# A change to a kernel

A Trainium2 kernel in raw Bass. Each change is traced through the code before it is run; then its result is given, and at the end why.

## The inputs

From the reference program:

~~~python
kernel_name = 'mk_adj_resnorm_d1_adj_r2_33b9d9'
_drawn_inputs = setup_inputs
def setup_inputs(seed: int=0):
    np.random.seed(seed)
    _w = jnp.asarray
    def _rec_inputs():
        import jax
        import jax.numpy as jnp
        _gk = jax.random.key(seed)
        x = -0.0001538 + 1 * jax.random.normal(jax.random.fold_in(_gk, 1), (16, 512, 384), jnp.float32)
        _a = jax.random.bernoulli(jax.random.fold_in(_gk, 2), 0.03125, (16, 512, 512))
        _a = jnp.logical_or(_a, jnp.swapaxes(_a, -1, -2))
        _a = jnp.logical_or(_a, jnp.eye(512, dtype=bool))
        _af = _a.astype(jnp.float32)
        _af = _af * jax.random.uniform(jax.random.fold_in(_gk, 3), (16, 512, 512), jnp.float32, 0.05, 4.42607)
        adj = _af
        return (x, adj)
    x, adj = _rec_inputs()
    def _L0_gnn_setup():
        import jax, jax.numpy as jnp
        import numpy as np
        NUM_HEADS = 12
        HIDDEN = 384
        HEAD = HIDDEN // NUM_HEADS
        SCALE = HIDDEN ** (-0.5)
        key = jax.random.key(seed)
        ks = jax.random.split(key, 8)
        B, N = (16, 256)
        std = HIDDEN ** (-0.5)
        return {'x': jax.random.normal(ks[0], (B, N, HIDDEN), dtype=jnp.float32), 'encoding_bias': jax.random.normal(ks[1], (B, N, N), dtype=jnp.float32), 'Wq': jax.random.normal(ks[2], (HIDDEN, HIDDEN), dtype=jnp.float32) * std, 'Wk': jax.random.normal(ks[3], (HIDDEN, HIDDEN), dtype=jnp.float32) * std, 'Wv': jax.random.normal(ks[4], (HIDDEN, HIDDEN), dtype=jnp.float32) * std, 'bv': jax.random.normal(ks[5], (HIDDEN,), dtype=jnp.float32) * 0.01, 'Wo': jax.random.normal(ks[6], (HIDDEN, HIDDEN), dtype=jnp.float32) * std, 'bo': jax.random.normal(ks[7], (HIDDEN,), dtype=jnp.float32) * 0.01}
    _L0_gnn_all = _L0_gnn_setup()
    _L0_gnn_in = {k: v for k, v in _L0_gnn_all.items() if k in ('Wq', 'Wk', 'Wv', 'bv', 'Wo', 'bo')}
    del _L0_gnn_all
    return {'x': x, 'adj': adj, 'L0_gnn_Wq': _L0_gnn_in['Wq'], 'L0_gnn_Wk': _L0_gnn_in['Wk'], 'L0_gnn_Wv': _L0_gnn_in['Wv'], 'L0_gnn_bv': _L0_gnn_in['bv'], 'L0_gnn_Wo': _L0_gnn_in['Wo'], 'L0_gnn_bo': _L0_gnn_in['bo']}
def setup_inputs(seed=0):
    import zlib
    import numpy as np
    out = dict(_drawn_inputs(seed))
    spreads = {}
    factors = {'L0_gnn_bv': 5.148, 'L0_gnn_bo': 5.682}
    for name, (base, spread) in spreads.items():
        noise = np.random.default_rng([zlib.crc32(name.encode()), seed]).standard_normal(out[name].shape)
        drawn = base * np.exp(spread * noise) if base else spread * noise
        out[name] = jnp.asarray(drawn.astype(out[name].dtype))
    for name, factor in factors.items():
        out[name] = (out[name] * factor).astype(out[name].dtype)
    return out
~~~

## The kernel

This version passes the check below. Parts that the changes do not touch are left out, as marked.

~~~python
from contextlib import ExitStack
import concourse.bass as bass
from concourse import mybir
F32 = mybir.dt.float32
F32R = mybir.dt.float32r
ALU = mybir.AluOpType
ACT = mybir.ActivationFunctionType
AX = mybir.AxisListType
B, N, D = 16, 512, 384
HEADS = 12
HD = D // HEADS
P = 128
SCALE = float(D) ** -0.5
EPS = 1e-5
BIG = 3.0e38
G = D // P
A = P // HD
NT = N // P
HALVES = 2
PER_HALF = NT // HALVES
UNITS = G * HALVES * A * PER_HALF
UNITS_G = UNITS // G
UNITS_H = UNITS_G // HALVES
NHALF = G * HALVES
HN = N // HALVES
BLOCKS = 3
STACK_DMAS = BLOCKS * 2 * A
SLOTS = 3
# ... lines 29 to 47 stand in the diff
    return not (first and rel < 0) and not (last and rel > 0)
def unit(u):
    g, r = divmod(u, UNITS_G)
# ... lines 51 to 71 stand in the diff
        engine.wait_ge(semaphore, count)
def wait_apart(engine, semaphore, count, carried, met):
    count = worked_out(engine, count)
    engine.wait_ge(carried, met)
    engine.wait_ge(semaphore, count)
def worked_out(engine, count):
    return count if isinstance(count, int) else engine.to_reg(count)
def vector_evacs(b, u):
    return b * len(VECTOR_UNITS) + sum(v <= u for v in VECTOR_UNITS) - (
        sum(v > UNITS + u for v in VECTOR_UNITS) if u < 0 else 0)
def scalar_evacs(b, u):
    scalar_units = [v for v in range(UNITS) if v not in VECTOR_UNITS]
    return b * len(scalar_units) + sum(v <= u for v in scalar_units) - (
        sum(v > UNITS + u for v in scalar_units) if u < 0 else 0)
def build(nc, x, adj, wq, wk, wv, bv, wo, bo, out):
    with ExitStack() as ctx:
        def sb(name, shape, dt=F32):
            return ctx.enter_context(nc.sbuf_tensor(name, shape, dt))
        def bank(name):
            return ctx.enter_context(nc.psum_tensor(name, [P, N], F32))
# ... lines 92 to 95 left out
        bv_rows, bo_rows = sb("bv_rows", [P, D]), sb("bo_rows", [P, D])
        w_hi, w_lo = sb("w_hi", [P, 4, G, D], F32R), sb("w_lo", [P, 4, G, D], F32R)
        x_rows = sb("x_rows", [P, NT, D])
        resid = sb("resid", [P, NT, D])
        xt_hi, xt_lo = sb("xt_hi", [P, G, N], F32R), sb("xt_lo", [P, G, N], F32R)
        kt_hi, kt_lo = sb("kt_hi", [P, 2, N], F32R), sb("kt_lo", [P, 2, N], F32R)
        qt_hi, qt_lo = sb("qt_hi", [P, 2, N], F32R), sb("qt_lo", [P, 2, N], F32R)
        k_stack = sb("k_stack", [BLOCKS * HD, G, A, N], F32R)
        q_stack = sb("q_stack", [BLOCKS * HD, G, A, N], F32R)
        adj_rows = sb("adj_rows", [P, NT, N])
        v_rows = sb("v_rows", [P, NT, D])
        neg_a = sb("neg_a", [P, SLOTS, N])
        p_rows = sb("p_rows", [P, SLOTS, N])
        pt = sb("pt", [P, 2, A * NT * HN])
        o_cols = sb("o_cols", [P, N])
        ot_hi, ot_lo = sb("ot_hi", [P, G, N], F32R), sb("ot_lo", [P, G, N], F32R)
        y = sb("y", [P, 2, D])
        neg_max, row_sum = sb("neg_max", [P, UNITS]), sb("row_sum", [P, UNITS])
        k_sum = sb("k_sum", [P, G])
        k_sum_heads = sb("k_sum_heads", [P, P], F32R)
        lin_next, lin = sb("lin_next", [P, UNITS]), sb("lin", [P, UNITS])
        adj_sum = sb("adj_sum", [P, NT])
# ... lines 118 to 120 left out
        recip_heads = sb("recip_heads", [P, UNITS_G, HD])
# ... lines 122 to 125 left out
        o_bank = bank("o_bank")
        chunk_banks = [bank(f"chunk_bank{i}") for i in range(BANKS)]
        w_loaded, bias_loaded, x_loaded, resid_loaded = map(sem, ("w_loaded", "bias_loaded", "x_loaded", "resid_loaded"))
        adj_loaded = [sem(f"adj_loaded{t}") for t in range(NT)]
        stack_loaded = [sem(f"stack_loaded{g}") for g in range(G)]
        stored = [sem(f"stored{i}") for i in range(2)]
        ident_ready, mask_cleared, mask_ready = sem("ident_ready"), sem("mask_cleared"), sem("mask_ready")
        w_turned, w_hi_ready, w_lo_ready = sem("w_turned"), sem("w_hi_ready"), sem("w_lo_ready")
        x_turned, x_hi_ready, x_lo_ready = sem("x_turned"), sem("x_hi_ready"), sem("x_lo_ready")
        kq_done, kq_hi_ready, kq_lo_ready = sem("kq_done"), sem("kq_hi_ready"), sem("kq_lo_ready")
        k_sum_ready, lin_done, lin_read = sem("k_sum_ready"), sem("lin_done"), sem("lin_read")
        v_done, v_ready = sem("v_done"), sem("v_ready")
        scores_done, max_done, exp_done = sem("scores_done"), sem("max_done"), sem("exp_done")
        turned, pt_by_vector, pt_by_scalar = sem("turned"), sem("pt_by_vector"), sem("pt_by_scalar")
        pv_done, adj_summed, lin_moved, stats = sem("pv_done"), sem("adj_summed"), sem("lin_moved"), sem("stats")
        recip_ready, r_done, r_ready = sem("recip_ready"), sem("r_done"), sem("r_ready")
        o_ready, o_hi_ready, o_lo_ready = sem("o_ready"), sem("o_hi_ready"), sem("o_lo_ready")
        norm_scalars = sem("norm_scalars")
        proj_done, norm_step, y_ready, resid_ready = sem("proj_done"), sem("norm_step"), sem("y_ready"), sem("resid_ready")
# ... lines 145 to 154 stand in the diff
                return u, 0
            return (None, 0) if last else (u - UNITS, 1)
        block = ctx.enter_context(nc.Block())
        def bodies(engine, body, last_part):
            body(0, True, False)
            with engine.Fori(1, B - 1) as b:
                body(b, False, False)
            body(B - 1, False, True)
            last_part()
        @block.sync
        def _(sp):
            def load_x(b):
                wait(sp, x_turned, G * b)
                sp.dma_start(x_rows[:, :, :], x[bass.ds(b, 1)].rearrange("o (t p) d -> p (o t) d", p=P)).then_inc(x_loaded, 16)
            def load_adj(b, t):
                sp.dma_start(adj_rows[:, t, :], adj[bass.ds(b, 1), t * P:(t + 1) * P, :].rearrange("o p n -> p (o n)")).then_inc(adj_loaded[t], 16)
            def load_resid(b):
                stores = worked_out(sp, 16 * (NT // 2) * b)
                wait(sp, norm_step, 4 * NT * b)
                for slot in stored:
                    wait(sp, slot, stores)
                sp.dma_start(resid[:, :, :], x[bass.ds(b, 1)].rearrange("o (t p) d -> p (o t) d", p=P)).then_inc(resid_loaded, 16)
            def stack(b, g):
                parts_made = worked_out(sp, 2 * G * b + 2 * g + 2)
                wait(sp, scores_done, UNITS * (b - 1) + UNITS_G * (g + 1))
                sp.wait_ge(kq_lo_ready, parts_made)
                for a in range(A):
                    own = slice(HD * a, HD * a + HD)
                    for to, parts in ((k_stack, (kt_hi, kt_lo, kt_hi)), (q_stack, (qt_hi, qt_hi, qt_lo))):
                        for j, part in enumerate(parts):
                            sp.dma_start(to[HD * j:HD * j + HD, g, a, :].bitcast(F32), part[own, g % 2, :].bitcast(F32)).then_inc(stack_loaded[g], 16)
            def store(b, t):
                sp.wait_ge(y_ready, NT * b + t + 1)
                sp.dma_start(out[bass.ds(b, 1), t * P:(t + 1) * P, :].rearrange("o p d -> p (o d)"), y[:, t % 2, :]).then_inc(stored[t % 2], 16)
            for w, src in enumerate((wq, wk, wv, wo)):
                sp.dma_start(w_rows[:, w, :, :], src.rearrange("(t p) i -> p t i", p=P)).then_inc(w_loaded, 16)
            load_x(0)
            for rows, src in ((bv_rows, bv), (bo_rows, bo)):
                sp.dma_start(rows[:, :], src.rearrange("(o d) -> o d", o=1).broadcast_to([P, D])).then_inc(bias_loaded, 16)
            for t in range(NT):
                load_adj(0, t)
            for g in range(G):
                stack(0, g)
            def body(b, first, last):
                if not last:
                    load_x(b + 1)
                if not first:
                    for t in range(NT):
                        store(b - 1, t)
                load_resid(b)
                if not last:
                    stack(b + 1, 0)
                    stack(b + 1, 1)
                    for half in range(HALVES):
                        sp.wait_ge(max_done, UNITS * b + UNITS - UNITS_H * (HALVES - 1 - half))
                        for n2 in range(PER_HALF):
                            load_adj(b + 1, half * PER_HALF + n2)
                    stack(b + 1, 2)
            def last_part():
                for t in range(NT):
                    store(B - 1, t)
                for slot in stored:
                    sp.wait_ge(slot, 16 * NT // 2 * B)
            bodies(sp, body, last_part)
        @block.gpsimd
        def _(pool):
            nc.gpsimd.memset(ident[:, :], 0.0).then_inc(mask_cleared, 1)
            nc.gpsimd.memset(head_mask[:, :], 0.0).then_inc(mask_cleared, 1)
# ... lines 223 to 227 left out
            for a in range(A):
                own = slice(HD * a, HD * a + HD)
                if a:
                    pool.wait_ge(mask_ready, a)
                nc.gpsimd.memset(head_mask[own, own], 1.0).then_inc(mask_ready, 1)
            def add_bias(b):
                pool.wait_ge(resid_loaded, 16 * (b + 1))
                nc.gpsimd.tensor_tensor(resid[:, :, :], resid[:, :, :], bo_rows[:, :].unsqueeze(1).broadcast_to([P, NT, D]),
                                        ALU.add).then_inc(resid_ready, 1)
            def spread(b, g):
                wait(pool, r_done, G * b + g)
                wait_apart(pool, stats, 6 * (G * b + g + 1), bias_loaded, 32)
                nc.gpsimd.tensor_copy(recip_heads[:, :, :], recip_live[:, :].unsqueeze(2).broadcast_to([P, UNITS_G, HD])).then_inc(recip_ready, 1)
            def low_part(b, g):
                pool.wait_ge(o_hi_ready, G * b + g + 1)
                nc.gpsimd.tensor_tensor(ot_lo[:, g, :], o_cols[:, :], ot_hi[:, g, :].bitcast(F32), ALU.subtract).then_inc(o_lo_ready, 1)
            def normalise(b, t):
                slot = t % 2
                wait_apart(pool, norm_step, 4 * (NT * b + t + 1), bias_loaded, 32)
                nc.gpsimd.tensor_scalar(neg_mean[:, slot, :], mv[:, slot, 0:1], -1.0, 0.0, ALU.mult, ALU.add).then_inc(norm_scalars, 1)
                nc.gpsimd.tensor_tensor(rstd[:, slot, :], variance[:, slot, :], minus_half[:, :], ALU.pow).then_inc(norm_scalars, 1)
                wait_apart(pool, norm_scalars, 2 * (NT * b + t + 1), bias_loaded, 32)
                nc.gpsimd.tensor_scalar(y[:, slot, :], y[:, slot, :], neg_mean[:, slot, :], rstd[:, slot, :], ALU.add, ALU.mult).then_inc(y_ready, 1)
            pool.wait_ge(mask_ready, A)
            pool.wait_ge(bias_loaded, 32)
            def body(b, first, last):
                if not first:
                    spread(b - 1, 2)
                    low_part(b - 1, 2)
                    for t in range(NT):
                        normalise(b - 1, t)
                add_bias(b)
                for g in range(G - 1):
                    spread(b, g)
                    low_part(b, g)
            def last_part():
                spread(B - 1, 2)
                low_part(B - 1, 2)
                for t in range(NT):
                    normalise(B - 1, t)
            bodies(pool, body, last_part)
        @block.tensor
        def _(pe):
            def turn_w(i, bank):
                w, t = divmod(i, G)
                for s in range(G):
                    last = pe.transpose(bank[:, s * P:(s + 1) * P], w_rows[:, w, s, t * P:(t + 1) * P], ident[:, :])
                last.then_inc(w_turned, 1)
            def turn_x(b, t, bank):
                pe.wait_ge(x_loaded, 16 * (b + 1))
# ... lines 278 to 295 stand in the diff
                for t in range(NT):
                    rows = slice(t * P, (t + 1) * P)
# ... lines 298 to 308 stand in the diff
                    last = pe.transpose(bank[:, t * P:(t + 1) * P], recip_heads[:, t * A:(t + 1) * A, :].rearrange("p a d -> p (a d)"), ident[:, :])
                last.then_inc(r_done, 1)
            def scores(b, u):
                g, half, a, n2, t = unit(u)
                if u % UNITS_G == 0:
                    pe.wait_ge(stack_loaded[g], 16 * STACK_DMAS * (b + 1))
                wait(pe, max_done, UNITS * b + u - 1)
                pe.matmul(score_bank[u % 2][:, :], q_stack[:, g, a, t * P:(t + 1) * P], k_stack[:, g, a, :],
                          start=True, stop=True).then_inc(scores_done, 1)
            def turn_p(b, u):
                pe.wait_ge(exp_done, UNITS * b + u + 1)
                if (u - 2) % UNITS in VECTOR_UNITS:
                    wait(pe, pt_by_vector, vector_evacs(b, u - 2))
                else:
                    wait(pe, pt_by_scalar, scalar_evacs(b, u - 2))
# ... lines 324 to 357 stand in the diff
                if chunk is not None:
                    kind, index, b = chunk
                    pe.wait_ge(*{
                        "w": (w_lo_ready, index + 1),
                        "x": (x_lo_ready, G * b + index + 1),
                        "k": (kq_lo_ready, 2 * G * b + 2 * index + 1),
                        "q": (kq_lo_ready, 2 * G * b + 2 * index + 2),
                        "lin": (lin_read, G * b + index + 1),
                        "v": (v_ready, NT * b + index + 1),
                        "o": (norm_step, 4 * (NT * b + index) + 1),
                        "r": (r_ready, G * b + index + 1),
# ... lines 369 to 379 stand in the diff
                for s in range(UNITS):
# ... lines 381 to 397 stand in the diff
            def exponential(b, u):
                act.wait_ge(max_done, UNITS * b + u + 1)
# ... lines 400 to 406 stand in the diff
                    nc.scalar.activation(w_hi[:, w, t, :], bank[:, 0:D], ACT.Copy, scale=SCALE if w == 0 else 1.0).then_inc(w_hi_ready, 1)
                if kind == "x":
                    act.wait_ge(x_turned, G * b + index + 1)
                    nc.scalar.activation(xt_hi[:, index, :], bank[:, :], ACT.Copy).then_inc(x_hi_ready, 1)
                if kind in ("k", "q"):
                    act.wait_ge(kq_done, 2 * G * b + 2 * index + 1 + (kind == "q"))
                    if kind == "k":
                        wait(act, stack_loaded[{0: 2, 1: 1, 2: 0}[index]], 16 * STACK_DMAS * (b + (index == 2)))
                        nc.scalar.activation(kt_hi[:, index % 2, :], bank[:, :], ACT.Copy, accum_out=k_sum[:, index:index + 1]).then_inc(kq_hi_ready, 1)
                    else:
                        nc.scalar.activation(qt_hi[:, index % 2, :], bank[:, :], ACT.Copy).then_inc(kq_hi_ready, 1)
                if kind == "r":
                    act.wait_ge(r_done, G * b + index + 1)
                    wait(act, o_lo_ready, G * b + index)
                    nc.scalar.activation(o_cols[:, :], bank[:, :], ACT.Copy).then_inc(r_ready, 1)
            def round_o(b, g):
                act.wait_ge(o_ready, G * b + g + 1)
                if g == 0:
                    wait(act, proj_done, NT * b)
                nc.scalar.activation(ot_hi[:, g, :], o_cols[:, :], ACT.Copy).then_inc(o_hi_ready, 1)
            def take_pt(b, u):
                g, half, a, n2, t = unit(u)
                h = g * HALVES + half
                act.wait_ge(turned, UNITS * b + u + 1)
# ... lines 431 to 438 stand in the diff
                for s in range(UNITS):
                    u, rel = ahead(s, AHEAD, last)
                    if u is not None:
# ... lines 442 to 454 stand in the diff
        def _(dve):
            def row_max(b, u):
                g, half, a, n2, t = unit(u)
                if u in (0, 1, UNITS_H, UNITS_H + 1):
                    dve.wait_ge(adj_loaded[t], 16 * (b + 1))
                wait(dve, exp_done, UNITS * b + u + 1 - SLOTS)
                wait_apart(dve, scores_done, UNITS * b + u + 1, adj_loaded[t], 16)
                nc.vector.tensor_tensor_reduce(neg_a[:, u % SLOTS, :], score_bank[u % 2][:, :], adj_rows[:, t, :], -1.0, BIG,
                                               ALU.add, ALU.min, neg_max[:, u:u + 1]).then_inc(max_done, 1)
            def chunk(b, kind, index, bank):
                if kind == "w":
                    w, t = divmod(index, G)
                    dve.wait_ge(w_hi_ready, index + 1)
                    nc.vector.scalar_tensor_tensor(w_lo[:, w, t, :], bank[:, 0:D], SCALE if w == 0 else 1.0,
                                                   w_hi[:, w, t, :].bitcast(F32), ALU.mult, ALU.subtract).then_inc(w_lo_ready, 1)
                if kind == "x":
                    dve.wait_ge(x_hi_ready, G * b + index + 1)
                    nc.vector.tensor_tensor(xt_lo[:, index, :], bank[:, :], xt_hi[:, index, :].bitcast(F32), ALU.subtract).then_inc(x_lo_ready, 1)
                if kind in ("k", "q"):
                    hi, lo = (kt_hi, kt_lo) if kind == "k" else (qt_hi, qt_lo)
                    dve.wait_ge(kq_hi_ready, 2 * G * b + 2 * index + 1 + (kind == "q"))
                    if kind == "k":
                        nc.vector.tensor_scalar(k_sum_heads[:, :], head_mask[:, :], k_sum[:, index:index + 1], None, ALU.mult).then_inc(k_sum_ready, 1)
                    nc.vector.tensor_tensor(lo[:, index % 2, :], bank[:, :], hi[:, index % 2, :].bitcast(F32), ALU.subtract).then_inc(kq_lo_ready, 1)
                if kind == "lin":
                    dve.wait_ge(lin_done, G * b + index + 1)
                    of_heads = bank[:, :].rearrange("p (h n a d) -> p h a n d", h=HALVES, n=PER_HALF, a=A)[:, :, :, :, 0]
                    nc.vector.tensor_copy(lin_next[:, index * UNITS_G:(index + 1) * UNITS_G].rearrange("p (h a n) -> p h a n", h=HALVES, a=A),
                                          of_heads).then_inc(lin_read, 1)
                if kind == "v":
                    dve.wait_ge(v_done, NT * b + index + 1)
                    nc.vector.tensor_tensor(v_rows[:, index, :], bank[:, 0:D], bv_rows[:, :], ALU.add).then_inc(v_ready, 1)
                if kind == "o":
                    residual_norm(b, index, bank)
            def residual_norm(b, t, bank):
                done = 4 * (NT * b + t)
                slot = t % 2
                dve.wait_ge(proj_done, NT * b + t + 1)
                dve.wait_ge(resid_ready, b + 1)
                if t >= 2:
                    dve.wait_ge(stored[slot], 16 * (NT // 2 * b + t // 2))
                nc.vector.tensor_tensor(y[:, slot, :], bank[:, 0:D], resid[:, t, :], ALU.add).then_inc(norm_step, 1)
                dve.wait_ge(norm_step, done + 1)
                nc.vector.bn_stats(bn[:, slot, :], y[:, slot, :]).then_inc(norm_step, 1)
                wait_apart(dve, norm_step, done + 2, norm_step, 1)
                nc.vector.bn_aggr(mv[:, slot, :], bn[:, slot, :]).then_inc(norm_step, 1)
                dve.wait_ge(norm_step, done + 3)
                nc.vector.tensor_scalar(variance[:, slot, :], mv[:, slot, 1:2], EPS, None, ALU.add).then_inc(norm_step, 1)
            def sum_adj(b, half):
                nc.vector.tensor_reduce(adj_sum[:, half * PER_HALF:(half + 1) * PER_HALF],
                                        adj_rows[:, half * PER_HALF:(half + 1) * PER_HALF, :], AX.X, ALU.add).then_inc(adj_summed, 1)
            def move_lin(b):
                dve.wait_ge(lin_read, G * (b + 1))
                nc.vector.tensor_copy(lin[:, :], lin_next[:, :]).then_inc(lin_moved, 1)
            def reciprocals(b, g):
                cols = slice(g * UNITS_G, (g + 1) * UNITS_G)
                done = 6 * (G * b + g)
                def heads(ap):
                    return ap.rearrange("p (h a n) -> p h a n", h=HALVES, a=A)
                dve.wait_ge(exp_done, UNITS * b + (g + 1) * UNITS_G)
                dve.wait_ge(lin_moved, b + 1)
                dve.wait_ge(adj_summed, HALVES * (b + 1))
                nc.vector.tensor_tensor(heads(a_sum[:, :]), heads(lin[:, cols]),
                                        adj_sum[:, :].rearrange("p (h n) -> p h n", h=HALVES).unsqueeze(2).broadcast_to([P, HALVES, A, PER_HALF]),
# ... lines 519 to 521 left out
                dve.wait_ge(stats, done + 2)
                nc.vector.scalar_tensor_tensor(live[:, :], a_sum[:, :], 0.0, max_zero[:, :], ALU.is_equal, ALU.mult).then_inc(stats, 1)
                dve.wait_ge(stats, done + 4)
                nc.vector.tensor_scalar(live[:, :], live[:, :], -1.0, 1.0, ALU.mult, ALU.add).then_inc(stats, 1)
                dve.wait_ge(stats, done + 5)
                wait(dve, recip_ready, G * b + g)
                nc.vector.tensor_tensor(recip_live[:, :].rearrange("p (h n a) -> p h a n", h=HALVES, a=A), heads(recip[:, :]),
                                        heads(live[:, :]), ALU.mult).then_inc(stats, 1)
            def divide_o(b, g):
                dve.wait_ge(r_ready, G * b + g + 1)
                dve.wait_ge(pv_done, NHALF * b + (g + 1) * HALVES)
                nc.vector.tensor_tensor(o_cols[:, :], o_bank[:, :], o_cols[:, :], ALU.mult).then_inc(o_ready, 1)
            def take_pt(b, u):
                g, half, a, n2, t = unit(u)
                h = g * HALVES + half
                dve.wait_ge(turned, UNITS * b + u + 1)
                wait(dve, pv_done, NHALF * b + h - 1)
                nc.vector.tensor_copy(pt_tile(h)[:, a, :, n2 * P:(n2 + 1) * P],
# ... lines 540 to 547 stand in the diff
                for s in range(UNITS):
                    u, rel = ahead(s, AHEAD, last)
                    if u is not None:
                        row_max(b + rel, u)
                    if s == 0:
                        move_lin(b)
                    if s in ADJ_SUM_STEP:
# ... lines 555 to 572 stand in the diff
    import numpy as np
    import concourse.bacc as bacc
    from concourse.bass_utils import run_bass_kernel_spmd
    nc = bacc.Bacc("TRN2", target_bir_lowering=False, num_devices=1)
    given = {"x": x, "adj": adj, "wq": L0_gnn_Wq, "wk": L0_gnn_Wk, "wv": L0_gnn_Wv, "bv": L0_gnn_bv,
             "wo": L0_gnn_Wo, "bo": L0_gnn_bo}
    arrays = {name: np.ascontiguousarray(a) for name, a in given.items()}
    args = [nc.dram_tensor(name, a.shape, mybir.dt.from_np(a.dtype), kind="ExternalInput").ap() for name, a in arrays.items()]
    shape, dtype = OUTPUT
    out = nc.dram_tensor("out", shape, mybir.dt.from_np(np.dtype(dtype)), kind="ExternalOutput").ap()
    build(nc, *args, out)
    return run_bass_kernel_spmd(nc, [arrays], core_ids=[0]).results[0]["out"]
~~~

## The check

Each version is built for the chip and then run in the instruction-level simulator with its race detector on. The run must end, and the outputs must be finite and agree with the reference within bounds. A version can fail by a data race, a semaphore race, a deadlock, NaN or inf, wrong values, a read of memory that it has not written, or a refusal by the build. The simulator fills memory that was never written with NaN and refuses most reads of bytes that still belong to an earlier tile.

## Change 1, to the kernel above

~~~diff
--- before.py
+++ after.py
@@ -29,19 +29,21 @@
 SCORES_AHEAD = 3
 AHEAD = 2
 CHUNKS = [
-    (3, "r", 2, -1), (3, "v", 0, 0), (4, "v", 1, 0), (5, "v", 2, 0), (6, "v", 3, 0),
-    (8, "o", 0, -1), (10, "o", 1, -1), (11, "o", 2, -1), (12, "o", 3, -1),
-    (13, "x", 0, 1), (14, "x", 1, 1), (15, "x", 2, 1),
-    (18, "k", 0, 1), (19, "r", 0, 0), (20, "q", 0, 1), (22, "lin", 0, 1),
-    (23, "k", 1, 1), (26, "q", 1, 1), (28, "lin", 1, 1),
-    (34, "k", 2, 1), (35, "r", 1, 0), (37, "q", 2, 1), (39, "lin", 2, 1),
+    ((1, 2, 3), "v", 0, 0, 0), ((4,), "r", 2, -1, 2), ((4, 5, 6), "v", 1, 0, 1), ((6, 7, 8), "v", 2, 0, 0), ((8, 9, 10), "v", 3, 0, 1),
+    ((10,), "x", 0, 1, 2), ((11,), "x", 1, 1, 2), ((13,), "x", 2, 1, 2),
+    ((15, 16, 17), "k", 0, 1, 0), ((18, 19, 20), "q", 0, 1, 1), ((20,), "r", 0, 0, 2),
+    ((21, 22, 23), "o", 0, -1, 0), ((23,), "lin", 0, 1, 2), ((24, 25, 26), "o", 1, -1, 1), ((27, 28, 29), "o", 2, -1, 0),
+    ((30, 31, 32), "o", 3, -1, 1), ((33, 34, 35), "k", 1, 1, 0), ((36,), "r", 1, 0, 2), ((36, 37, 38), "q", 1, 1, 1),
+    ((39, 40, 41), "k", 2, 1, 0), ((41,), "lin", 1, 1, 2), ((42, 43, 44), "q", 2, 1, 1), ((46,), "lin", 2, 1, 2),
 ]
 VECTOR_READS_AFTER = 1
 BANKS = 3
-FIRST_CHUNKS = [("w", i) for i in range(4 * G)] + [("x", t) for t in range(G)] + [
-    (kind, g) for g in range(G) for kind in ("k", "q", "lin")]
-LAST_CHUNKS = [("r", 2)] + [("o", t) for t in range(NT)]
-PV_STEP = {8 * h + 9: (h, 0) for h in range(NHALF - 1)} | {1: (NHALF - 1, -1)}
+FIRST_CHUNKS = [(kind, index, i % BANKS) for i, (kind, index) in enumerate(
+    [("w", i) for i in range(4 * G)] + [("x", t) for t in range(G)] + [(kind, g) for g in range(G) for kind in ("k", "q", "lin")])]
+LAST_CHUNKS = [("r", 2, 2)] + [("o", t, t % 2) for t in range(NT)]
+PV_STEP = {(UNITS_H * h + 10 + m) % UNITS: (h, m, -((UNITS_H * h + 10 + m) // UNITS)) for h in range(NHALF) for m in range(NT)}
+ROUND_STEP = [33, 39, 7]
+DIVIDE_STEP = [22, 38, 6]
 ADJ_SUM_STEP = [4, 8]
 VECTOR_UNITS = [u for u in range(UNITS) if u % 3 == 1]
 def present(rel, first, last):
@@ -51,21 +53,17 @@
     half, r = divmod(r, UNITS_H)
     a, n2 = divmod(r, PER_HALF)
     return g, half, a, n2, half * PER_HALF + n2
-def chunk_bank(i):
-    return i % BANKS
-def before_in_bank(i, b, first, last):
-    for j in range(i - 1, -1, -1):
-        if chunk_bank(j) == chunk_bank(i) and present(CHUNKS[j][3], first, last):
-            return CHUNKS[j][1], CHUNKS[j][2], b + CHUNKS[j][3]
+def before_in_bank(bank, upto, b, first, last):
+    for steps, kind, index, rel, own in reversed(CHUNKS[:upto]):
+        if own == bank and present(rel, first, last):
+            return kind, index, b + rel
     if first:
-        return before_in_list(FIRST_CHUNKS, len(FIRST_CHUNKS), i, 0)
-    for j in range(len(CHUNKS) - 1, -1, -1):
-        if chunk_bank(j) == chunk_bank(i):
-            return CHUNKS[j][1], CHUNKS[j][2], b - 1 + CHUNKS[j][3]
-def before_in_list(chunks, upto, i, b):
-    for j in range(upto - 1, -1, -1):
-        if chunk_bank(j) == chunk_bank(i):
-            return *chunks[j], b
+        return before_in_list(FIRST_CHUNKS, len(FIRST_CHUNKS), bank, 0)
+    return [(kind, index, b - 1 + rel) for steps, kind, index, rel, own in CHUNKS if own == bank][-1]
+def before_in_list(chunks, upto, bank, b):
+    for kind, index, own in reversed(chunks[:upto]):
+        if own == bank:
+            return kind, index, b
     return None
 def wait(engine, semaphore, count):
     if not (isinstance(count, int) and count <= 0):
@@ -145,10 +143,10 @@
         def pt_tile(h):
             return pt[:, h % 2, :].rearrange("p (a m n) -> p a m n", a=A, m=NT)
         w_rows = pt[:, :, :].rearrange("p b f -> p (b f)")[:, 0:4 * G * D].rearrange("p (w t i) -> p w t i", w=4, t=G)
-        def body_chunks(step, first, last):
-            for i, (at, kind, index, rel) in enumerate(CHUNKS):
-                if at == step and present(rel, first, last):
-                    yield i, kind, index, rel
+        def done_chunks(step, first, last):
+            for steps, kind, index, rel, bank in CHUNKS:
+                if steps[-1] == step and present(rel, first, last):
+                    yield kind, index, rel, chunk_banks[bank]
         def ahead(step, lead, last):
             u = step + lead
             if u < UNITS:
@@ -278,18 +276,20 @@
                 for s in range(NT):
                     last = pe.transpose(bank[:, s * P:(s + 1) * P], x_rows[:, s, t * P:(t + 1) * P], ident[:, :])
                 last.then_inc(x_turned, 1)
-            def three_products(dst, pairs, done):
+            def three_products(dst, pairs, done, piece):
                 for n, (lhs, rhs) in enumerate(pairs):
-                    last = pe.matmul(dst, lhs, rhs, start=(n == 0), stop=(n == len(pairs) - 1))
-                last.then_inc(done, 1)
+                    if piece in (None, n * G // len(pairs)):
+                        last = pe.matmul(dst, lhs, rhs, start=(n == 0), stop=(n == len(pairs) - 1))
+                if piece in (None, G - 1):
+                    last.then_inc(done, 1)
             def parts(left, left_cols, right, right_cols):
                 return [(left[i][:, t, left_cols], right[j][:, t, right_cols])
                         for t in range(G) for i, j in ((0, 0), (0, 1), (1, 0))]
             def weight(w):
                 return (w_hi[:, w], w_lo[:, w])
-            def project_kq(b, w, g, bank):
+            def project_kq(b, w, g, bank, piece):
                 pe.wait_ge(x_lo_ready, G * (b + 1))
-                three_products(bank[:, :], parts(weight(w), slice(g * P, (g + 1) * P), (xt_hi, xt_lo), slice(0, N)), kq_done)
+                three_products(bank[:, :], parts(weight(w), slice(g * P, (g + 1) * P), (xt_hi, xt_lo), slice(0, N)), kq_done, piece)
             def linear_sums(b, g, bank):
                 pe.wait_ge(k_sum_ready, G * b + g + 1)
                 pe.wait_ge(kq_lo_ready, 2 * G * b + 2 * g + 2)
@@ -298,11 +298,11 @@
                     for n, part in enumerate((qt_hi, qt_lo)):
                         last = pe.matmul(bank[:, rows], part[:, g % 2, rows], k_sum_heads[:, :], start=(n == 0), stop=(n == 1))
                 last.then_inc(lin_done, 1)
-            def project_v(b, t, bank):
-                three_products(bank[:, 0:D], parts((xt_hi, xt_lo), slice(t * P, (t + 1) * P), weight(2), slice(0, D)), v_done)
-            def project_out(b, t, bank):
+            def project_v(b, t, bank, piece):
+                three_products(bank[:, 0:D], parts((xt_hi, xt_lo), slice(t * P, (t + 1) * P), weight(2), slice(0, D)), v_done, piece)
+            def project_out(b, t, bank, piece):
                 pe.wait_ge(o_lo_ready, G * (b + 1))
-                three_products(bank[:, 0:D], parts((ot_hi, ot_lo), slice(t * P, (t + 1) * P), weight(3), slice(0, D)), proj_done)
+                three_products(bank[:, 0:D], parts((ot_hi, ot_lo), slice(t * P, (t + 1) * P), weight(3), slice(0, D)), proj_done, piece)
             def turn_recip(b, g, bank):
                 pe.wait_ge(recip_ready, G * b + g + 1)
                 for t in range(NT):
@@ -324,34 +324,34 @@
                 for m in range(NT):
                     last = pe.transpose(turn_bank[u % 2][:, m * P:(m + 1) * P], p_rows[:, u % SLOTS, m * P:(m + 1) * P], ident[:, :])
                 last.then_inc(turned, 1)
-            def weigh_v(b, h):
+            def weigh_v(b, h, m):
                 g, half = divmod(h, HALVES)
-                if half == 0:
-                    wait(pe, o_ready, G * b + g)
                 if h == 0:
-                    pe.wait_ge(v_ready, NT * (b + 1))
-                pe.wait_ge(pt_by_vector, vector_evacs(b, UNITS_H * (h + 1) - 1))
-                pe.wait_ge(pt_by_scalar, scalar_evacs(b, UNITS_H * (h + 1) - 1))
-                tile = pt_tile(h)
-                for m in range(NT):
-                    for a in range(A):
-                        head = g * P + a * HD
-                        last = pe.matmul(o_bank[a * HD:(a + 1) * HD, half * HN:(half + 1) * HN], v_rows[:, m, head:head + HD],
-                                         tile[:, a, m, :], start=(m == 0), stop=(m == NT - 1), tile_position=(0, a * HD))
-                last.then_inc(pv_done, 1)
-            def chunk(b, kind, index, bank):
+                    pe.wait_ge(v_ready, NT * b + m + 1)
+                if m == 0:
+                    if half == 0:
+                        wait(pe, o_ready, G * b + g)
+                    pe.wait_ge(pt_by_vector, vector_evacs(b, UNITS_H * (h + 1) - 1))
+                    pe.wait_ge(pt_by_scalar, scalar_evacs(b, UNITS_H * (h + 1) - 1))
+                for a in range(A):
+                    head = g * P + a * HD
+                    last = pe.matmul(o_bank[a * HD:(a + 1) * HD, half * HN:(half + 1) * HN], v_rows[:, m, head:head + HD],
+                                     pt_tile(h)[:, a, m, :], start=(m == 0), stop=(m == NT - 1), tile_position=(0, a * HD))
+                if m == NT - 1:
+                    last.then_inc(pv_done, 1)
+            def chunk(b, kind, index, bank, piece=None):
                 if kind == "w":
                     turn_w(index, bank)
                 if kind == "x":
                     turn_x(b, index, bank)
                 if kind in ("k", "q"):
-                    project_kq(b, int(kind == "k"), index, bank)
+                    project_kq(b, int(kind == "k"), index, bank, piece)
                 if kind == "lin":
                     linear_sums(b, index, bank)
                 if kind == "v":
-                    project_v(b, index, bank)
+                    project_v(b, index, bank, piece)
                 if kind == "o":
-                    project_out(b, index, bank)
+                    project_out(b, index, bank, piece)
                 if kind == "r":
                     turn_recip(b, index, bank)
             def bank_free(chunk):
@@ -369,11 +369,11 @@
                     }[kind])
             pe.wait_ge(ident_ready, 1)
             pe.wait_ge(w_loaded, 64)
-            for i, (kind, index) in enumerate(FIRST_CHUNKS):
-                bank_free(before_in_list(FIRST_CHUNKS, i, i, 0))
+            for i, (kind, index, bank) in enumerate(FIRST_CHUNKS):
+                bank_free(before_in_list(FIRST_CHUNKS, i, bank, 0))
                 if kind == "k" and index == 0:
                     pe.wait_ge(w_lo_ready, 4 * G)
-                chunk(0, kind, index, chunk_banks[chunk_bank(i)])
+                chunk(0, kind, index, chunk_banks[bank])
             for u in range(SCORES_AHEAD):
                 scores(0, u)
             def body(b, first, last):
@@ -381,17 +381,20 @@
                     u, rel = ahead(s, SCORES_AHEAD, last)
                     if u is not None:
                         scores(b + rel, u)
-                    if s in PV_STEP and present(PV_STEP[s][1], first, last):
-                        weigh_v(b + PV_STEP[s][1], PV_STEP[s][0])
+                    if s in PV_STEP and present(PV_STEP[s][2], first, last):
+                        weigh_v(b + PV_STEP[s][2], *PV_STEP[s][0:2])
                     turn_p(b, s)
-                    for i, kind, index, rel in body_chunks(s, first, last):
-                        bank_free(before_in_bank(i, b, first, last))
-                        chunk(b + rel, kind, index, chunk_banks[chunk_bank(i)])
+                    for i, (steps, kind, index, rel, bank) in enumerate(CHUNKS):
+                        if s in steps and present(rel, first, last):
+                            if s == steps[0]:
+                                bank_free(before_in_bank(bank, i, b, first, last))
+                            chunk(b + rel, kind, index, chunk_banks[bank], steps.index(s) if len(steps) > 1 else None)
             def last_part():
-                weigh_v(B - 1, NHALF - 1)
-                for i, (kind, index) in enumerate(LAST_CHUNKS):
-                    bank_free(before_in_list(LAST_CHUNKS, i, i, B - 1) or before_in_bank(len(CHUNKS) + (i - len(CHUNKS)) % BANKS, B - 1, False, True))
-                    chunk(B - 1, kind, index, chunk_banks[chunk_bank(i)])
+                for m in range(NT):
+                    weigh_v(B - 1, NHALF - 1, m)
+                for i, (kind, index, bank) in enumerate(LAST_CHUNKS):
+                    bank_free(before_in_list(LAST_CHUNKS, i, bank, B - 1) or before_in_bank(bank, len(CHUNKS), B - 1, False, True))
+                    chunk(B - 1, kind, index, chunk_banks[bank])
             bodies(pe, body, last_part)
         @block.scalar
         def _(act):
@@ -400,7 +403,7 @@
                 wait(act, turned, UNITS * b + u + 1 - SLOTS)
                 nc.scalar.activation(p_rows[:, u % SLOTS, :], neg_a[:, u % SLOTS, :], ACT.Exp, bias=neg_max[:, u:u + 1],
                                      scale=-1.0, accum_out=row_sum[:, u:u + 1]).then_inc(exp_done, 1)
-            def chunk(b, kind, index, bank, i):
+            def chunk(b, kind, index, bank):
                 if kind == "w":
                     w, t = divmod(index, G)
                     act.wait_ge(w_turned, index + 1)
@@ -431,8 +434,8 @@
                 wait(act, pv_done, NHALF * b + h - 1)
                 nc.scalar.activation(pt_tile(h)[:, a, :, n2 * P:(n2 + 1) * P],
                                      turn_bank[u % 2][:, :].rearrange("p (m n) -> p m n", m=NT), ACT.Copy).then_inc(pt_by_scalar, 1)
-            for i, (kind, index) in enumerate(FIRST_CHUNKS):
-                chunk(0, kind, index, chunk_banks[chunk_bank(i)], i)
+            for kind, index, bank in FIRST_CHUNKS:
+                chunk(0, kind, index, chunk_banks[bank])
             for u in range(AHEAD):
                 exponential(0, u)
             def body(b, first, last):
@@ -442,13 +445,13 @@
                         exponential(b + rel, u)
                     if s not in VECTOR_UNITS:
                         take_pt(b, s)
-                    for i, kind, index, rel in body_chunks(s, first, last):
-                        chunk(b + rel, kind, index, chunk_banks[chunk_bank(i)], i)
-                    for i, kind, index, rel in body_chunks(s - VECTOR_READS_AFTER - 2, first, last):
-                        if kind == "r":
-                            round_o(b + rel, index)
+                    for kind, index, rel, bank in done_chunks(s, first, last):
+                        chunk(b + rel, kind, index, bank)
+                    if s in ROUND_STEP and not (first and s == ROUND_STEP[2]):
+                        g = ROUND_STEP.index(s)
+                        round_o(b - (g == 2), g)
             def last_part():
-                chunk(B - 1, "r", 2, chunk_banks[0], 0)
+                chunk(B - 1, "r", 2, chunk_banks[2])
                 round_o(B - 1, 2)
             bodies(act, body, last_part)
         @block.vector
@@ -540,8 +543,8 @@
                                       turn_bank[u % 2][:, :].rearrange("p (m n) -> p m n", m=NT)).then_inc(pt_by_vector, 1)
             dve.wait_ge(mask_ready, A)
             dve.wait_ge(bias_loaded, 32)
-            for i, (kind, index) in enumerate(FIRST_CHUNKS):
-                chunk(0, kind, index, chunk_banks[chunk_bank(i)])
+            for kind, index, bank in FIRST_CHUNKS:
+                chunk(0, kind, index, chunk_banks[bank])
             for u in range(AHEAD):
                 row_max(0, u)
             def body(b, first, last):
@@ -555,18 +558,18 @@
                         sum_adj(b, ADJ_SUM_STEP.index(s))
                     if s % UNITS_G == UNITS_G - 1:
                         reciprocals(b, s // UNITS_G)
-                    for i, kind, index, rel in body_chunks(s - VECTOR_READS_AFTER, first, last):
-                        chunk(b + rel, kind, index, chunk_banks[chunk_bank(i)])
-                    for i, kind, index, rel in body_chunks(s - VECTOR_READS_AFTER - 1, first, last):
-                        if kind == "r":
-                            divide_o(b + rel, index)
+                    for kind, index, rel, bank in done_chunks(s - VECTOR_READS_AFTER, first, last):
+                        chunk(b + rel, kind, index, bank)
+                    if s in DIVIDE_STEP and not (first and s == DIVIDE_STEP[2]):
+                        g = DIVIDE_STEP.index(s)
+                        divide_o(b - (g == 2), g)
                     if s in VECTOR_UNITS:
                         take_pt(b, s)
             def last_part():
                 divide_o(B - 1, 2)
-                for i, (kind, index) in enumerate(LAST_CHUNKS):
+                for kind, index, bank in LAST_CHUNKS:
                     if kind == "o":
-                        chunk(B - 1, kind, index, chunk_banks[chunk_bank(i)])
+                        chunk(B - 1, kind, index, chunk_banks[bank])
             bodies(dve, body, last_part)
 OUTPUT = ((B, N, D), "float32")
 def kernel(x, adj, L0_gnn_Wq, L0_gnn_Wk, L0_gnn_Wv, L0_gnn_bv, L0_gnn_Wo, L0_gnn_bo):
~~~

### Trace

1. Hunks in order.
- CHUNKS: a tuple of steps and a bank per chunk; "v","k","q","o" become three pieces in banks 0/1, and "r","x","lin" use bank 2. The "o" chunks move from steps 8-12 to 21-32. FIRST_CHUNKS and LAST_CHUNKS carry a bank. PV_STEP is per m. ROUND_STEP and DIVIDE_STEP are new.
- `before_in_bank` / `before_in_list`: lookup by bank.
- `done_chunks`: scalar and vector take a chunk at its last step.
- `three_products`, `project_*`: `piece` added; for a chunk in pieces the increment comes only with piece 2.
- `weigh_v(b, h, m)`: split by m, `v_ready` per m, `pv_done` at m == 3.
- PE body: chunks in pieces; tail: `weigh_v` by m, chunks whole.
- Scalar: `round_o` by ROUND_STEP. Vector: `divide_o` by DIVIDE_STEP. Pool and sync are untouched.

2. Pieces: 9 pairs, `n * G // 9` gives 0,0,0,1,1,1,2,2,2. The start flag falls in piece 0 and the stop flag in piece 2. Does another writer enter the bank between pieces? Bank 0 spans are 1-3, 6-8, 15-17, 21-23, 27-29, 33-35, 39-41. Bank 1 spans are 4-6, 8-10, 18-20, 24-26, 30-32, 36-38, 42-44. Bank 2 has single steps 4,10,11,13,20,23,36,41,46. No spans overlap, so no foreign start flag clears a group.

3. Bank reuse: k0 at step 15 finds v2 and waits `v_ready`; lin1 at 41 finds r1 and waits `r_ready`. For `first`, r2 and the "o" chunks are absent, and the search falls to FIRST_CHUNKS or earlier entries. Per-bank list order equals time order, so each lookup names the true predecessor.

4. `v_rows` against late `weigh_v`: h=5 of b-1 reads slice m at steps 2,3,4,5. v0..v3 finish at 3,6,8,10, so `v_done` follows the read of the same slice in PE order; the Trainium skill's TensorE page states that matmuls start and complete in program order. The new reads for h=0 are at 10..13 behind `pe.wait_ge(v_ready, NT * b + m + 1)`, with v3 taken at DVE step 11. Closed.

5. `pt`: half h waits `pv_done` at 6b+h-1, and h-2 finishes at PE step 8h-3, before unit 8h. `o_bank`: divides at 22, 38, 6 follow the last matmuls at 21, 37, 5; `wait(pe, o_ready, G * b + g)` guards steps 10, 26, 42. Both hold.

6. `xt_hi`: v3's last piece and x0 are both at step 10, with v3 listed first. Scalar writes only after `x_turned`, hence after v3's reads. Fine.

7. `ot_hi`: round at 33 waits `proj_done` 4b, reached after step 32's piece. `o_cols`: r1 on scalar at 36 waits `o_lo_ready`. These close in themselves.

8. `k_sum_heads` is one buffer without slots. Its writer is vector's "k" chunk: `dve.wait_ge(kq_hi_ready, ...)` then `tensor_scalar(k_sum_heads...)`. Its reader is `linear_sums`. Is lin(g) read before k(g+1) writes? lin0 at PE step 23, k1 finishes at 35: its `kq_done` comes after lin0, so that pair is ordered. lin1 is at step 41 and k2's last piece is also at 41, listed first: `((39, 40, 41), "k", 2, 1, 0), ((41,), "lin", 1, 1, 2)`.

9. Body 0, step 41, chunks for b=1. PE issues k2's piece 2 and increments `kq_done` to 2*3+4+1 = 11. It then issues the eight lin1 matmuls reading `k_sum_heads`. Scalar waits `kq_done` 11, copies `kt_hi`, and raises `kq_hi_ready` to 11. Vector at step 42 takes k2 first: it waits `kq_hi_ready` 11 and overwrites `k_sum_heads` with group 2. Its wait for `lin_done` is in the following lin1 chunk, too late.

10. Could another wait order it? Vector step 42's `row_max` takes unit 44 and needs `scores_done` 45, issued at the top of PE step 41, before lin1. Scalar's step 41 waits `turned` 42, from `turn_p(41)`, also before lin1. Its wait for k2, `stack_loaded[0]`, concerns DMAs that depend on k0/q0 parts and earlier scores. lin1's own `k_sum_ready` 5 was met by k1, and `kq_lo_ready` 10 by q1. Nothing follows from lin1 to the vector write: a read and a write of the same SBUF bytes are unordered. The former steps, lin1 at 28 and k2 at 34, had the order through `kq_done`. FIRST_CHUNKS also keeps lin1 ahead of k2.

11. Does lin2 have the same fault? It reads at 46; the next k0 finishes at step 17 of the next body, after lin2 in PE order. Ordered.

12. Pool order against moved "o" chunks: pool's body b runs `spread(b - 1, 2)`, `low_part(b - 1, 2)`, four `normalise(b - 1, t)`, `add_bias(b)`, then `spread(b, 0)`. In body 1, PE step 20 runs r0, `pe.wait_ge(recip_ready, 4)`. Only `spread` increments `recip_ready`: three from block 0, the fourth after the normalises. `normalise(0, 0)` waits `norm_step` 4, which needs `proj_done` 1. That comes from o0 at PE steps 21-23, behind the blocked step 20.

13. Does anything break this cycle? Vector's `residual_norm` waits `proj_done`, and no other line raises it in body 1. So body 1 hangs for certain. Body 0 has no "o" and no normalise, so it passes its r0 and reaches step 41.

14. New operands: a piece has the same shapes and dtypes as before, and `tile_position` is unchanged. No buffer grows and no index leaves its list, so nothing suggests a build refusal.

15. Weighing: two faults. The unordered `k_sum_heads` pair occurs in body 0 at steps 41/42 on every schedule as a missing order. The cycle PE r0 → pool normalise → PE o0 is certain but is reached only in body 1, step 20. An order-based detector should report the former first. If it reports only on overlap in time, or after the run, the hang would show instead. The forecast is a data race on `k_sum_heads`, with deadlock the close second.

Verdict before the run: it fails with a data race (chance of passing: 2 in 100).

### Result

The version failed with a data race.

~~~text
RaceCondition: Single-core race (core 0)
WRITE(k_sum_heads) without proper synchronization with prior op READ(k_sum_heads) which is PE instruction #520, but this WRITE is only synchronized with PE instructions through #512.
Prior Instruction I-1390 :  PE Matmult out=[dt.float32@chunk_bank2_set+384:[[512, 128], [1, 128]]] in=[dt.float32r@k_sum_heads_set:[[128, 128], [1, 128]], dt.float32r@qt_lo_set+896:[[1024, 128], [1, 128]]] start_tensor_calc=False stop_tensor_calc=True tile_size=(128, 128) tile_position=(0, 0)  update:S[lin_done]++1
Current Instruction I-4545 : DVE TensorScalarPtr wait:S[kq_hi_ready]>=11 out=[dt.float32r@k_sum_heads_set:[[128, 128], [1, 128]]] in=[dt.float32@head_mask_set:[[128, 128], [1, 128]], dt.float32@k_sum_set+2:[[3, 128], [1, 1]]] op0=AluOpType.mult reverse0=False op1=AluOpType.bypass reverse1=False apply_transpose=False is_tensor_scalar_addr=False is_scalar_tensor_tensor=False is_tensor_tensor_scan=False negate_second_output=False  update:S[k_sum_ready]++1
~~~

## Trying a fix

Step 9 found this: DVE's write of `k_sum_heads`, behind `kq_hi_ready` 11, is ordered through PE #512, while lin1's read is #520. List lin1 before k2 at step 41. Steps 12 and 13's hang also needs `spread(b, 0)` before the normalises, with `low_part(b, 0)` after them.

~~~diff
--- before.py
+++ after.py
@@ -35,5 +35,5 @@
     ((21, 22, 23), "o", 0, -1, 0), ((23,), "lin", 0, 1, 2), ((24, 25, 26), "o", 1, -1, 1), ((27, 28, 29), "o", 2, -1, 0),
     ((30, 31, 32), "o", 3, -1, 1), ((33, 34, 35), "k", 1, 1, 0), ((36,), "r", 1, 0, 2), ((36, 37, 38), "q", 1, 1, 1),
-    ((39, 40, 41), "k", 2, 1, 0), ((41,), "lin", 1, 1, 2), ((42, 43, 44), "q", 2, 1, 1), ((46,), "lin", 2, 1, 2),
+    ((41,), "lin", 1, 1, 2), ((39, 40, 41), "k", 2, 1, 0), ((42, 43, 44), "q", 2, 1, 1), ((46,), "lin", 2, 1, 2),
 ]
 VECTOR_READS_AFTER = 1
@@ -253,8 +253,11 @@
                     spread(b - 1, 2)
                     low_part(b - 1, 2)
+                spread(b, 0)
+                if not first:
                     for t in range(NT):
                         normalise(b - 1, t)
                 add_bias(b)
-                for g in range(G - 1):
+                low_part(b, 0)
+                for g in range(1, G - 1):
                     spread(b, g)
                     low_part(b, g)
~~~

At step 41 lin1 now precedes k2's last piece, so `kq_done` 11 covers its reads. `spread(b, 0)` needs only r2 and `reciprocals(b, 0)`, so r0 at 20 no longer waits for o0. `low_part(b, 0)` must stay behind the normalises, because `round_o` waits for all four projections and o2 needs a store. Counts keep their order. The residual load before r1 needs nothing from PE step 36. A further hidden ordering fault is the remaining risk. Chance of passing: 86 in 100.

The patched version passed the check.

The run confirms no race and no hang in the simulator; the patched version was not run on a chip. It cures both faults, though neither hunk was run alone. k2's last piece loses its lead over lin1, and the normalises now wait behind `spread(b, 0)`; `low_part(b, 0)` stood behind `add_bias(b)` before the patch too. The forecast's "needs only r2 and `reciprocals(b, 0)`" is false: `spread(b, 0)` also waits for `bias_loaded` 32 and, in pool order, follows `low_part(b - 1, 2)` where that runs.

## Why change 1 failed

A wait covers PE work only up to the instruction that raised the count; the message and the code both show it. Before the change, lin1 at 28 and k2 at 34 let `kq_done` cover the read. For the hang: a queue issues in order, so no wait may need work queued behind it.

A chip has the same gap: the Trainium skill's overview says engines synchronize only through semaphores. lin1 could read group 2's sums. No run on a chip shows whether its timing exposes this.

The trace in hindsight. The forecast was right. Step 9 decided it, with step 10 excluding other orders. The result settles the doubt of step 15 about which fault is reported first; that order was partly a guess about when the detector reports. The cycle of steps 12 and 13 recounts correctly, but no run showed the hang. The patched version does not have it, since `spread(b, 0)` stands before the normalises. Step 1 is false in one point that decided nothing: vector takes a chunk one step after its last, by `done_chunks(s - VECTOR_READS_AFTER, first, last)`. No deciding step rested on left-out lines. The try did in one place: it takes lines 519 to 521 of `reciprocals` to wait for nothing that needs o0, and the run that ended bears this out.

To carry over. When chunks are rescheduled or split, check for each buffer or slot that one engine reads and another overwrites that a wait or a barrier before the next write covers the last reader: the increment a wait counts must be the reader's own or one ordered after the reader. Then recheck the fixed order on every other queue for cycles.
